# A change to a kernel

A Trainium2 kernel in raw Bass. Each change is traced through the code before it is run; then its result is given, and at the end why.

## The inputs

From the reference program:

~~~python
kernel_name = 'mk_gnn_preln_d1_gnn_r8_3d1fe4'
_drawn_inputs = setup_inputs
def setup_inputs(seed: int=0):
    np.random.seed(seed)
    _w = jnp.asarray
    def _rec_inputs():
        import jax
        import jax.numpy as jnp
        _gk = jax.random.key(seed)
        x = -0.0002117 + 1 * jax.random.normal(jax.random.fold_in(_gk, 1), (12500, 256), jnp.float32)
        src = jax.random.randint(jax.random.fold_in(_gk, 2), (200000,), 0, 12500, jnp.int32)
        dst = jax.random.randint(jax.random.fold_in(_gk, 3), (200000,), 0, 12500, jnp.int32)
        _o = jnp.argsort(dst, stable=True)
        src = src[_o]
        dst = dst[_o]
        return (x, src, dst)
    x, src, dst = _rec_inputs()
    def _L0_gnn_setup():
        import jax, jax.numpy as jnp
        import numpy as np
        N = 12500
        D = 256
        E = 37500
        BN_EPS = 1e-05
        def _batchnorm(x, gamma, beta):
            mean = jnp.mean(x, axis=0)
            var = jnp.var(x, axis=0)
            return (x - mean) * jax.lax.rsqrt(var + BN_EPS) * gamma + beta
        key = jax.random.key(seed)
        ks = jax.random.split(key, 8)
        h = jax.random.normal(ks[0], (N, D), dtype=jnp.float32)
        edge_index = jax.random.randint(ks[1], (2, E), 0, N, dtype=jnp.int64)
        W1 = jax.random.normal(ks[2], (D, 2 * D), dtype=jnp.float32) / np.sqrt(D)
        b1 = jnp.zeros((2 * D,), dtype=jnp.float32)
        g1 = jnp.ones((2 * D,), dtype=jnp.float32)
        bt1 = jnp.zeros((2 * D,), dtype=jnp.float32)
        W2 = jax.random.normal(ks[3], (2 * D, D), dtype=jnp.float32) / np.sqrt(2 * D)
        b2 = jnp.zeros((D,), dtype=jnp.float32)
        g2 = jnp.ones((D,), dtype=jnp.float32)
        bt2 = jnp.zeros((D,), dtype=jnp.float32)
        eps_gin = jnp.zeros((), dtype=jnp.float32)
        return {'h': h, 'edge_index': edge_index, 'W1': W1, 'b1': b1, 'g1': g1, 'bt1': bt1, 'W2': W2, 'b2': b2, 'g2': g2, 'bt2': bt2, 'eps_gin': eps_gin}
    _L0_gnn_all = _L0_gnn_setup()
    _L0_gnn_in = {k: v for k, v in _L0_gnn_all.items() if k in ('W1', 'b1', 'g1', 'bt1', 'W2', 'b2', 'g2', 'bt2', 'eps_gin')}
    del _L0_gnn_all
    return {'x': x, 'src': src, 'dst': dst, 'L0_gnn_W1': _L0_gnn_in['W1'], 'L0_gnn_b1': _L0_gnn_in['b1'], 'L0_gnn_g1': _L0_gnn_in['g1'], 'L0_gnn_bt1': _L0_gnn_in['bt1'], 'L0_gnn_W2': _L0_gnn_in['W2'], 'L0_gnn_b2': _L0_gnn_in['b2'], 'L0_gnn_g2': _L0_gnn_in['g2'], 'L0_gnn_bt2': _L0_gnn_in['bt2'], 'L0_gnn_eps_gin': _L0_gnn_in['eps_gin']}
def setup_inputs(seed=0):
    import zlib
    import numpy as np
    out = dict(_drawn_inputs(seed))
    spreads = {'L0_gnn_b1': (0.0, 0.8),
     'L0_gnn_g1': (1.0, 0.2),
     'L0_gnn_bt1': (0.0, 0.302),
     'L0_gnn_b2': (0.0, 0.8),
     'L0_gnn_g2': (1.0, 0.2),
     'L0_gnn_bt2': (0.0, 0.1)}
    factors = {}
    for name, (base, spread) in spreads.items():
        noise = np.random.default_rng([zlib.crc32(name.encode()), seed]).standard_normal(out[name].shape)
        drawn = base * np.exp(spread * noise) if base else spread * noise
        out[name] = jnp.asarray(drawn.astype(out[name].dtype))
    for name, factor in factors.items():
        out[name] = (out[name] * factor).astype(out[name].dtype)
    return out
~~~

## The kernel

This version passes the check below. Parts that the changes do not touch are left out, as marked.

~~~python
import concourse.bass as bass
from concourse import mybir
from contextlib import ExitStack
P = 128
D = 256
F = 512
# ... lines 7 to 12 stand in the diff
LN_EPS = BN_EPS = 1e-5
BANK = 512
Q = 4
QN = Q * P
XU = 8
XW = Q * D
X_FIRST = 7
X_EARLY = 16
def ceil(a, b):
    return -(-a // b)
def build(nc, x, src, dst, W1, b1, g1, bt1, W2, b2, g2, bt2, eps_gin, out):
    f32, i32 = mybir.dt.float32, mybir.dt.int32
    ALU = mybir.AluOpType
    ACT = mybir.ActivationFunctionType
    X = mybir.AxisListType.X
    N, E = x.shape[0], src.shape[0]
    NI = ceil(E, P * SLOTS)
# ... lines 30 to 38 stand in the diff
    REDGE = E % P
    NZ = NT * P + W
    GW = max(w for w in range(1, BANK + 1) if N % w == 0)
    NW = N // GW
# ... lines 43 to 70 stand in the diff
        tab_i = [work[:, n * EB * P:(n + 1) * EB * P].bitcast(i32).rearrange("p (b e) -> p b e", e=P) for n in (0, 1)]
        tab_f = [work[:, (2 + n) * EB * P:(3 + n) * EB * P].rearrange("p (b e) -> p b e", e=P) for n in (0, 1)]
        piece = [once[:, sum(ONCE[:n]):sum(ONCE[:n + 1])] for n in range(len(ONCE))]
        g_row, g_h = work[:, 0:D], work[:, D:2 * D]
        g_sel = work[:, 2 * D:2 * D + GW]
        g_iota = work[:, 1024:1024 + GW]
        g_dst = work[:, 1600:1601]
        g_stat, g_mv, g_nb = work[:, 1610:1616], work[:, 1620:1622], work[:, 1624:1625]
        g_idx = work[:, 1632:1633].bitcast(i32)
# ... lines 80 to 86 stand in the diff
        early_ = piece[0]
        first_i = early_[0:SLOTS, 0:P].bitcast(i32)
        first_f = early_[0:SLOTS, P:2 * P]
        row0 = early_[:, 2 * P:3 * P]
        base_f = early_[:, 384:384 + NG]
        sched = early_[:, 384 + NG:384 + 2 * NG].bitcast(i32)
        iota_w = sb("iota_w", [P, W])
        ident = sb("ident", [P, P])
        prm = early_[0:18, 384 + 2 * NG:384 + 2 * NG + P]
        prmT = sb("prmT", [P, 18])
        b1T, g1T, bt1T = prmT[:, 0:4], prmT[:, 4:8], prmT[:, 8:12]
        b2T, g2T, bt2T = prmT[:, 12:14], prmT[:, 14:16], prmT[:, 16:18]
        eps1 = sb("eps1", [P, 1])
# ... lines 100 to 102 left out
        st = sb("st", [P, 2, GT, 6])
        mv = sb("mv", [P, 2, GT, 2])
        nb = sb("nb", [P, 2, GT])
        xt = piece[5]
        xst = sb("xst", [P, 6])
# ... lines 108 to 119 stand in the diff
        mv1 = sb("mv1", [P, FB, 2])
        sc1 = sb("sc1", [P, FB])
        sh1 = sb("sh1", [P, FB])
        tmp1 = sb("tmp1", [P, FB])
        mv2 = sb("mv2", [P, DB, 2])
        sc2 = sb("sc2", [P, DB])
# ... lines 126 to 134 stand in the diff
        flag_ps = ps[0:1, 5, 0:P]
        g_ps = ps[:, 6:8, :]
        c_ps = [[ps[:, 2 * b + f, :] for f in range(DB)] for b in (0, 1)]
        o_ps = [ps[:, 4 + 2 * b:6 + 2 * b, :] for b in (0, 1)]
        s_ident, s_iota, s_pad, s_zero, s_w = (sem(n) for n in ("s_ident", "s_iota", "s_pad", "s_zero", "s_w"))
        s_apart = sem("s_apart")
        s_first, s_firstf, s_firstT = sem("s_first"), sem("s_firstf"), sem("s_firstT")
        s_tab = [sem("s_tab_src"), sem("s_tab_dst")]
        s_prm, s_par = sem("s_prm"), sem("s_par")
        s_tabf, s_tr, s_trc = ([sem(f"{a}_{b}") for b in ("src", "dst")] for a in ("s_tabf", "s_tr", "s_trc"))
        s_base, s_pre, s_flagT, s_flag = sem("s_base"), sem("s_pre"), sem("s_flagT"), sem("s_flag")
        s_gd, s_gi, s_gr, s_gs, s_gh, s_gm, s_gp, s_gv, s_gq, s_gend = (
            sem(n) for n in ("s_gd", "s_gi", "s_gr", "s_gs", "s_gh", "s_gm", "s_gp", "s_gv", "s_gq", "s_gend"))
        s_idx = sem("s_idx")
# ... lines 149 to 154 stand in the diff
        s_bn1, s_bn2, s_root1, s_root2 = sem("s_bn1"), sem("s_bn2"), sem("s_root1"), sem("s_root2")
        s_tin = [sem(f"s_tin{b}") for b in range(2)]
        s_u, s_c, s_y, s_yst = sem("s_u"), sem("s_c"), sem("s_y"), sem("s_yst")
        s_x = [sem(f"s_x{b}") for b in range(XU)]
        s_o = sem("s_o")
        s_rl, s_oT, s_sum = sem("s_rl"), sem("s_oT"), sem("s_sum")
# ... lines 161 to 170 left out
        def at_least(i, least):
            return not isinstance(i, int) or i >= least
# ... lines 173 to 178 left out
        def chunks(eng, un, n_full, body, tail):
            rounds = n_full // un
            def round_(r):
                for k in range(un):
                    body(r * un + k, k, r)
            if rounds:
                over(eng, 1, rounds, round_)
            for q in range(rounds * un, n_full):
                body(q, q % un, q // un)
            if TAILN:
                tail(n_full, n_full % un, n_full // un)
# ... lines 190 to 195 left out
        def _(sp):
            sp.dma_start(first_i, src[0:SLOTS * P].rearrange("(t e) -> t e", e=P)).then_inc(s_first, 16)
# ... lines 198 to 201 left out
            sp.wait_ge(s_pad, 2)
            for n, a in ((1, dst), (0, src)):
                at = FULLB * P * P
# ... lines 205 to 212 left out
            for a in (b1, g1, bt1, b2, g2, bt2):
                k = a.shape[0] // P
                sp.dma_start(prm[r:r + k, :], a.rearrange("(r c) -> r c", c=P)).then_inc(s_prm, 16)
                r += k
            sp.dma_start(eps1[:, :], eps_gin.partition_broadcast(P)).then_inc(s_prm, 16)
            sp.dma_start(W1s[:, :, :], W1.rearrange("(k p) n -> p k n", p=P)).then_inc(s_w, 16)
            sp.dma_start(W2s[:, :, :], W2.rearrange("(k p) n -> p k n", p=P)).then_inc(s_w, 16)
            def load_node_tile(c, n=P):
# ... lines 221 to 234 stand in the diff
                    sp.wait_ge(s_x[k], 16 * r)
                sp.dma_start(x_place(q, rows_),
# ... lines 237 to 262 stand in the diff
                    load_t(q, k, r)
# ... lines 264 to 270 stand in the diff
                            (at_tin, s_u, FB * (last[0] + 1)),
                            (at_u + 2, s_c, last[1] + 1),
                            (at_u, s_c, last[0] + 1)):
                for q in range(m, min(m + 2, NQF)):
                    sp.wait_ge(s, v)
                    load_x(q)
            if TAILN:
                sp.wait_ge(s_rl, DB)
                load_x(NQF, TAILN // 4)
        @block.gpsimd
        def _(pool):
            nc.gpsimd.memset(tab_i[0][:, EB - 1, :], 0).then_inc(s_pad, 1)
            nc.gpsimd.memset(tab_i[1][:, EB - 1, :], N).then_inc(s_pad, 1)
            nc.gpsimd.memset(ident[:, :], 0.0).then_inc(s_ident, 1)
# ... lines 285 to 291 stand in the diff
            nc.gpsimd.memset(aggT[:, :, 0:ZP], 0.0).then_inc(s_zero, 1)
            def gather(i):
                for j in range(GI):
                    g = i * GI + j
                    tiles = tiles_of(i, j)
                    if not tiles:
                        continue
                    if at_least(i, 1):
                        pool.wait_ge(s_h, g - GI + 1)
                    wait_apart(pool, s_idx, g + 1)
                    for k in range(tiles):
                        s = j * GT + k
                        nc.gpsimd.indirect_dma_start(
                            out=rows[:, s, :], out_offset=None, in_=x[:, :],
                            in_offset=bass.IndirectOffsetOnAxis(ap=idx[:, s:s + 1], axis=0)).then_inc(s_rows[j], 16)
# ... lines 307 to 328 left out
        def _(dve):
            V = nc.vector
            def partial_moments(rows_of, stats, s_stats):
                for r, o in zip(rows_of, stats):
                    last = V.bn_stats(o, r)
                last.then_inc(s_stats, 1)
            def moments(stats, mean_var, s_stats, s_mean, v):
                wait_apart(dve, s_stats, v)
                for o, m in zip(stats, mean_var):
                    last = V.bn_aggr(m, o)
# ... lines 339 to 345 left out
            def own(instruction):
                done[0] += 1
                instruction.then_inc(s_par, 1)
                dve.wait_ge(s_par, done[0])
# ... lines 350 to 358 left out
            V.tensor_copy(idx[:, :], misc_ps[:, 0:SLOTS]).then_inc(s_idx, GI)
# ... lines 360 to 365 left out
            for b in range(NTR):
                w = min(4, EB - 4 * b) * P
                dve.wait_ge(s_tr[1], b + 1)
                V.tensor_copy(dst_f[:, 4 * b * P:4 * b * P + w], tr_ps[1][b % 2][:, 0:w]).then_inc(s_trc[1], 1)
# ... lines 370 to 373 left out
            def mean_and_var(i, j):
                g, r = i * GI + j, j % 2
                if at_least(g, 2):
                    dve.wait_ge(s_h, g - 1)
                moments([st[:, r, k, :] for k in range(GT)], [mv[:, r, k, :] for k in range(GT)], s_bn, s_mv, g + 1)
            def scale(i, j):
                r = j % 2
# ... lines 381 to 386 stand in the diff
            def next_rows(i, j):
                V.tensor_copy(idx[:, j * GT:(j + 1) * GT],
                              src_i[:, bass.ds((i + 1) * SLOTS + j * GT, GT)]).then_inc(s_idx, 1)
            statistics(0, 0)
            mean_and_var(0, 0)
# ... lines 392 to 399 stand in the diff
            own(V.tensor_scalar(iota_w[:, :], iota_w[:, :], -HALF, None, ALU.add))
            selection(0, 0)
            statistics(0, 1)
            mean_and_var(0, 1)
            own(V.tensor_tensor(base_f, base_f, sched, ALU.subtract))
# ... lines 405 to 408 left out
            mean_and_var(0, 2)
            own(V.tensor_reduce(chk[:, 0:1], rel, X, ALU.max, apply_absolute_value=True))
            own(V.tensor_reduce(chk[:, 1:2], base_f, X, ALU.min))
            own(V.tensor_scalar(chk[:, 2:3], chk[:, 0:1], -1.0, 2 * HALF, ALU.mult, ALU.add))
# ... lines 413 to 419 stand in the diff
            dve.wait_ge(s_flagT, 2)
            own(V.tensor_reduce(flag_f[:, :], flag_ps, X, ALU.min))
            V.tensor_scalar(flag[:, :], flag_f[:, :], HALF, None, ALU.is_ge).then_inc(s_flag, 1)
            V.tensor_copy(prmT[:, :], prm_ps).then_inc(s_par, 1)
            V.tensor_scalar(eps1[:, :], eps1[:, :], 1.0, None, ALU.add).then_inc(s_par, 1)
            dve.wait_ge(s_par, done[0] + 2)
# ... lines 426 to 432 stand in the diff
            dve.wait_ge(s_zero, 6)
            dve.wait_ge(s_pre, 2)
            with dve.If(ok < 1):
                dve.wait_ge(s_iota, 3)
                V.memset(g_nb, 0.0).then_inc(s_gd, 1)
                with dve.Fori(0, TILES) as t:
                    own = t * (4 + 2 * NW) + 1
                    dve.wait_ge(s_gd, own)
                    V.tensor_copy(g_idx, src_i[:, bass.ds(t, 1)]).then_inc(s_gi, 1)
                    V.tensor_copy(g_dst, dst_f[:, bass.ds(t, 1)]).then_inc(s_gd, 1)
                    dve.wait_ge(s_gr, 16 * t + 16)
                    V.bn_stats(g_stat, g_row).then_inc(s_gd, 1)
                    wait_apart(dve, s_gd, own + 2)
# ... lines 446 to 448 left out
                    dve.wait_ge(s_gd, own + 3)
                    V.scalar_tensor_tensor(g_nb, g_mv[:, 0:1], -1.0, g_mv[:, 1:2], ALU.mult, ALU.mult).then_inc(s_gs, 1)
                    dve.wait_ge(s_gh, t + 1)
                    V.memset(g_nb, 0.0).then_inc(s_gd, 1)
                    with dve.Fori(0, NW) as w:
                        n = t * NW + w
                        dve.wait_ge(s_gd, own + 4 + 2 * w)
                        V.tensor_tensor(g_sel, g_iota, g_dst.to_broadcast([P, GW]), ALU.is_equal).then_inc(s_gm, 1)
                        dve.wait_ge(s_gm, n + 1)
                        V.tensor_scalar(g_dst, g_dst, float(-GW), None, ALU.add).then_inc(s_gd, 1)
                        dve.wait_ge(s_gp, n + 1)
                        z = aggT[:, :, bass.ds(w * GW, GW)]
                        V.tensor_tensor(z, z, g_ps[:, :, 0:GW], ALU.add).then_inc(s_gd, 1)
# ... lines 462 to 474 stand in the diff
            def mean_and_var_node_tile(c, n=P):
# ... lines 476 to 533 stand in the diff
                    last = V.bn_aggr(mean_var[:, f, :], stats_[:, f, :])
                last.then_inc(s_own, 1)
                dve.wait_ge(s_root, 1)
                V.reciprocal(tmp[:, :], tmp[:, :]).then_inc(s_own, 1)
                dve.wait_ge(s_own, 2)
                V.tensor_tensor(scale[:, :], tmp[:, :], gT, ALU.mult).then_inc(s_own, 1)
                dve.wait_ge(s_own, 3)
# ... lines 541 to 547 stand in the diff
                    y = aggT[:, f, bass.ds(q * QN, n)]
                    last = V.scalar_tensor_tensor(y, c_ps[k % 2][f][:, 0:n], b2T[:, f:f + 1], y, ALU.add, ALU.add)
                last.then_inc(s_y, 1)
                dve.wait_ge(s_y, q + 1)
                for f in range(DB):
                    last = V.bn_stats(st2[:, f, bass.ds(q * 6, 6)], aggT[:, f, bass.ds(q * QN, n)])
                last.then_inc(s_yst, 1)
            chunks(dve, 4, NQF, y_chunk, lambda q, k, r: y_chunk(q, k, r, TAILN))
            batch_norm(st2, mv2, g2T, bt2T, sc2, sh2, tmp2, DB, s_bn2, s_root2, s_yst, NQ)
            def residual(q, k, r, rows_=P):
                dve.wait_ge(s_x[k], 16 * r + 16)
                dve.wait_ge(s_oT, q + 1)
                V.tensor_tensor(x_place(q, rows_), o_ps[k % 2][0:rows_, :, :],
                                x_place(q, rows_), ALU.add).then_inc(s_sum, 1)
            chunks(dve, XU, NQF, residual, lambda q, k, r: residual(q, k, r, TAILN // 4))
        @block.scalar
        def _(act):
            S = nc.scalar
            act.preload_act_table(ACT.Sqrt)
            def zero_step(n):
                S.memzero(aggT[:, :, ZA[n]:ZA[n + 1]]).then_inc(s_zero, 1)
# ... lines 569 to 572 left out
            for b in range(NTR):
                w = min(4, EB - 4 * b) * P
                act.wait_ge(s_tr[0], b + 1)
                S.copy(src_i[:, 4 * b * P:4 * b * P + w], tr_ps[0][b % 2][:, 0:w]).then_inc(s_trc[0], 1)
            def root(i, j):
                act.wait_ge(s_mv, i * GI + j + 1)
                var = mv[:, j % 2, :, 1]
                S.activation(var, var, ACT.Sqrt, bias=LN_EPS).then_inc(s_sd, 1)
            def root_node_tile(c, n=P):
                act.wait_ge(s_xmv, c + 1)
                S.activation(xmv[0:n, 1:2], xmv[0:n, 1:2], ACT.Sqrt, bias=LN_EPS).then_inc(s_xsd, 1)
            def normalise(i, j):
                g, r = i * GI + j, j % 2
                act.wait_ge(s_st, g + 1)
                if at_least(g, 2):
                    act.wait_ge(s_agg, g - 1)
                for k in range(GT):
                    last = S.activation(hrow[:, r, k, :], rows[:, j * GT + k, :], ACT.Relu,
                                        bias=nb[:, r, k:k + 1], scale=mv[:, r, k, 1:2])
                last.then_inc(s_h, 1)
            def norm_node_tile(c, n=P):
                act.wait_ge(s_xst, c + 1)
# ... lines 595 to 612 stand in the diff
                    zero_step(2)
                normalise(0, j)
            act.wait_ge(s_flag, 1)
            ok = act.value_load(flag[0:1, 0:1], min_val=0, max_val=1)
            with act.If(ok < 1):
                with act.Fori(0, TILES) as t:
                    act.wait_ge(s_gv, t + 1)
                    S.activation(g_mv[:, 1:2], g_mv[:, 1:2], ACT.Sqrt, bias=LN_EPS).then_inc(s_gq, 1)
                    act.wait_ge(s_gs, t + 1)
                    S.activation(g_h, g_row, ACT.Relu, bias=g_nb, scale=g_mv[:, 1:2]).then_inc(s_gh, 1)
# ... lines 623 to 667 stand in the diff
                if at_least(q, 2):
                    act.wait_ge(s_oT, q - 1)
                for f in range(DB):
                    S.activation(rl[k % 2][:, f, 0:n], aggT[:, f, bass.ds(q * QN, n)], ACT.Relu,
                                 bias=sh2[:, f:f + 1], scale=sc2[:, f:f + 1]).then_inc(s_rl, 1)
            chunks(act, XU, NQF, relu2, lambda q, k, r: relu2(q, k, r, TAILN))
        @block.tensor
        def _(pe):
            T = nc.tensor
            pe.wait_ge(s_ident, 2)
            pe.wait_ge(s_firstf, 1)
            T.transpose(misc_ps[:, 0:SLOTS], first_f, ident[0:SLOTS, 0:SLOTS]).then_inc(s_firstT, 1)
            def table(n, banks):
                pe.wait_ge(s_tabf[n], 1)
                for b in banks:
                    if b >= 2:
                        pe.wait_ge(s_trc[n], b - 1)
                    for m in range(min(4, EB - 4 * b)):
                        last = T.transpose(tr_ps[n][b % 2][:, m * P:(m + 1) * P], tab_f[n][:, 4 * b + m, :],
                                           ident[:, :])
                    last.then_inc(s_tr[n], 1)
            table(1, range(NTR))
# ... lines 690 to 723 stand in the diff
            pe.wait_ge(s_prm, 16 * 7)
            T.transpose(prm_ps, prm[:, :], ident[0:18, 0:18]).then_inc(s_flagT, 1)
            pe.wait_ge(s_pre, 1)
            T.transpose(flag_ps, chk[:, 3:4], ident[:, :]).then_inc(s_flagT, 1)
            pe.wait_ge(s_flag, 1)
            ok = pe.value_load(flag[0:1, 0:1], min_val=0, max_val=1)
            with pe.If(ok < 1):
                with pe.Fori(0, TILES) as t:
                    wait_apart(pe, s_gh, t + 1)
                    with pe.Fori(0, NW) as w:
                        pe.wait_ge(s_gm, t * NW + w + 1)
                        for f in range(DB):
                            last = T.matmul(g_ps[:, f, 0:GW], g_h[:, f * P:(f + 1) * P], g_sel, start=True, stop=True)
# ... lines 737 to 770 stand in the diff
                    pe.wait_ge(s_y, q - 1)
                for m in range(DB):
                    for f in range(FB):
                        if m == 0:
                            pe.wait_ge(s_u, FB * q + f + 1)
                        last = T.matmul(c_ps[k % 2][m][:, 0:n], W2s[:, f, m * P:(m + 1) * P], u[:, k % 2, f, 0:n],
                                        start=f == 0, stop=f == FB - 1)
                last.then_inc(s_c, 1)
            chunks(pe, 4, NQF, times_W2, lambda q, k, r: times_W2(q, k, r, TAILN))
            keep_warm(16)
            def transpose_out(q, k, r, n=QN):
                if at_least(q, 2):
                    pe.wait_ge(s_sum, q - 1)
                for f in range(DB):
                    pe.wait_ge(s_rl, DB * q + f + 1)
                    for m in range(4):
                        at = (m % 2) * D + f * P
                        last = T.transpose(o_ps[k % 2][0:n // 4, m // 2, at:at + P],
                                           rl[k % 2][:, f, m:n:4], ident[:, :])
                last.then_inc(s_oT, 1)
# ... lines 791 to 809 left out
~~~

## The check

Each version is built for the chip and then run in the instruction-level simulator with its race detector on. The run must end, and the outputs must be finite and agree with the reference within bounds. A version can fail by a data race, a semaphore race, a deadlock, NaN or inf, wrong values, a read of memory that it has not written, or a refusal by the build. The simulator fills memory that was never written with NaN and refuses most reads of bytes that still belong to an earlier tile.

## Change 1, to the kernel above

~~~diff
--- before.py
+++ after.py
@@ -7,6 +7,8 @@
 DB, FB = D // P, F // P
 GT = 4
 GI = 4
+PG = 2
+WT = GT * GI // PG
 SLOTS = GT * GI
 W = 96
 HALF = (W - 1) / 2
@@ -30,9 +32,10 @@
     NT = ceil(N, P)
     assert NI == NT and NI >= 4 and N % 4 == 0 and NI * GI <= BANK
     LASTN = N - P * (NT - 1)
-    NG, NE = NI * GI, NI * SLOTS
+    NG, NE = NI * PG, NI * SLOTS
     TILES = ceil(E, P)
-    GROUPS = ceil(TILES, GT)
+    HALVES = ceil(TILES, GT)
+    assert ceil(TILES, WT) == NG and SLOTS - (NE - TILES) > WT
     EB = ceil(NE, P)
     FULLB = E // (P * P)
     RROWS = E // P - FULLB * P
@@ -43,28 +46,29 @@
     LAG = 2
     NQF, NQ = N // QN, ceil(N, QN)
     TAILN = N - NQF * QN
+    assert LAG == 2 and NT % Q == 2 and TAILN == P + LASTN
     ctx = ExitStack()
     with ctx:
         def sb(name, shape, dt=f32):
             return ctx.enter_context(nc.sbuf_tensor(name, shape, dt))
         def sem(name):
             return ctx.enter_context(nc.semaphore(name))
-        t_dram = nc.dram_tensor("t_T", (NT, P, FB * P), f32, kind="Internal").ap()
+        t_dram = nc.dram_tensor("t_T", (NQ, P, FB, QN), f32, kind="Internal").ap()
         aggT = sb("aggT", [P, DB, NZ])
-        n_st1, n_w1, n_sel, n_tb, n_zt = max(FB * NT * 6, 512 + 2 * NG), DB * F, 2 * GT * W, FB * P, DB * P
-        ONCE = [n_st1, n_w1, n_sel, n_tb, n_zt, D, D]
-        MAIN = [8192, sum(ONCE), 2 * EB * P + NE, (SLOTS + 2 * GT) * D]
+        n_early, n_w1, n_sel = max(FB * NQ * 6, 384 + 2 * NG + P), DB * F, 2 * GT * W
+        n_tb, n_zt = FB * QN, DB * QN
+        ONCE = [n_early, n_w1, n_sel, n_tb, n_zt, D, D, 2 * D]
+        MAIN = [X_FIRST * XW, sum(ONCE), 2 * EB * P + NE, (SLOTS + 2 * GT) * D]
         U_AT = X_EARLY * XW
         TIN_AT = U_AT + 2 * FB * QN
-        ST2_AT = TIN_AT + 2 * Q * FB * P
+        ST2_AT = TIN_AT + 2 * FB * QN
         assert TIN_AT >= sum(MAIN[:2])
         assert NQF * XW <= ST2_AT
         arena = sb("arena", [P, max(sum(MAIN), ST2_AT + DB * NQ * 6)])
         work, once, tables, ring = (arena[:, sum(MAIN[:n]):sum(MAIN[:n + 1])] for n in range(4))
-        LAST_AT = X_FIRST * XW
-        assert LAST_AT >= 4 * EB * P and LAST_AT + DB * P + FB * P <= 8192
+        assert MAIN[0] >= 4 * EB * P and (DB + FB) * TAILN <= EB * P
         u = arena[:, U_AT:TIN_AT].rearrange("p (b f n) -> p b f n", b=2, n=QN)
-        tin = arena[:, TIN_AT:ST2_AT].rearrange("p (b c f n) -> p b c f n", b=2, c=Q, n=P)
+        tin = arena[:, TIN_AT:ST2_AT].rearrange("p (b f n) -> p b f n", b=2, n=QN)
         st2 = arena[:, ST2_AT:ST2_AT + DB * NQ * 6].rearrange("p (f s) -> p f s", f=DB)
         rows = ring[:, 0:SLOTS * D].rearrange("p (s d) -> p s d", d=D)
         hrow = ring[:, SLOTS * D:].rearrange("p (b s d) -> p b s d", b=2, d=D)
@@ -80,7 +84,7 @@
         src_i = tables[:, 0:EB * P].bitcast(i32)
         dst_f = tables[:, EB * P:2 * EB * P]
         rel = tables[:, 2 * EB * P:2 * EB * P + NE]
-        rel_g = rel.rearrange("p (g k) -> p g k", k=GT)
+        rel_g = rel.rearrange("p (g k) -> p g k", k=WT)
         idx = sb("idx", [P, SLOTS], i32)
         base_i = sb("base_i", [1, NG], i32)
         sel = piece[2].rearrange("p (b k w) -> p b k w", b=2, w=W)
@@ -108,12 +112,14 @@
         xmv = sb("xmv", [P, 2])
         xnb = sb("xnb", [P, 1])
         hx = piece[6]
-        zt = [a.rearrange("p (f n) -> p f n", n=P) for a in (piece[4], work[:, LAST_AT:LAST_AT + n_zt])]
-        tb = [a.rearrange("p (f n) -> p f n", n=P) for a in
-              (piece[3], work[:, LAST_AT + n_zt:LAST_AT + n_zt + n_tb])]
+        zt = piece[4].rearrange("p (f n) -> p f n", n=QN)
+        tb = piece[3].rearrange("p (f n) -> p f n", n=QN)
+        zt_last = tables[:, 0:DB * TAILN].rearrange("p (f n) -> p f n", n=TAILN)
+        tb_last = tables[:, DB * TAILN:(DB + FB) * TAILN].rearrange("p (f n) -> p f n", n=TAILN)
+        win_sb = [piece[7][0:W, b * D:(b + 1) * D] for b in (0, 1)]
         W1s = piece[1].rearrange("p (k n) -> p k n", n=F)
         W2s = sb("W2s", [P, FB, D])
-        st1 = piece[0][:, 0:FB * NT * 6].rearrange("p (f s) -> p f s", f=FB)
+        st1 = piece[0][:, 0:FB * NQ * 6].rearrange("p (f s) -> p f s", f=FB)
         x_tail = aggT[:, :, 0:QN]
         rl = [W2s.rearrange("p f d -> p (f d)").rearrange("p (f n) -> p f n", n=QN),
               sb("rl_odd", [P, DB, QN])]
@@ -126,9 +132,10 @@
         sh2 = sb("sh2", [P, DB])
         tmp2 = sb("tmp2", [P, DB])
         ps = ctx.enter_context(nc.psum_tensor("ps", [P, 8, BANK], f32))
-        agg_ps = [ps[:, b, 0:DB * W].rearrange("p (f w) -> p f w", w=W) for b in (0, 1)]
-        hT_ps = [ps[:, b, 0:D].rearrange("p (f n) -> p f n", n=P) for b in (2, 5, 6)]
-        t_ps = [ps[:, b, :].rearrange("p (f n) -> p f n", n=P) for b in (3, 4)]
+        win_ps = [ps[0:W, b, 0:D] for b in (0, 1)]
+        winT_ps = ps[:, 2, 0:DB * W].rearrange("p (f w) -> p f w", w=W)
+        hT_ps, hT_last = (ps[:, b, 0:D].rearrange("p (f n) -> p f n", n=P) for b in (3, 0))
+        t_ps = [ps[:, 4 + m, :] for m in range(FB)]
         tr_ps = [[ps[:, 2 + b, :] for b in (0, 1)], [ps[:, 4 + b, :] for b in (0, 1)]]
         misc_ps = ps[:, 6, :]
         prm_ps = ps[:, 7, 0:18]
@@ -149,6 +156,7 @@
         s_rows = [sem(f"s_rows{j}") for j in range(GI)]
         s_bn, s_mv, s_sd, s_rstd, s_st, s_h, s_sel, s_agg, s_add = (
             sem(n) for n in ("s_bn", "s_mv", "s_sd", "s_rstd", "s_st", "s_h", "s_sel", "s_agg", "s_add"))
+        s_ev, s_wT = sem("s_ev"), sem("s_wT")
         s_xt, s_xbn, s_xmv, s_xsd, s_xrs, s_xst, s_hx, s_hT, s_hTc, s_zt, s_t, s_tb, s_tst, s_td = (
             sem(n) for n in ("s_xt", "s_xbn", "s_xmv", "s_xsd", "s_xrs", "s_xst", "s_hx", "s_hT", "s_hTc", "s_zt",
                              "s_t", "s_tb", "s_tst", "s_td"))
@@ -221,14 +229,12 @@
                 if at_least(c, 1):
                     sp.wait_ge(s_hx, c)
                 sp.dma_start(xt[0:n, :], x[bass.ds(c * P, n), :]).then_inc(s_xt, 16)
-            def store_tT(c, b=0):
-                sp.wait_ge(s_tb, c + 1)
-                sp.dma_start(t_dram[bass.ds(c, 1), :, :].rearrange("c p f -> (c p) f"),
-                             tb[b].rearrange("p f n -> p (f n)")).then_inc(s_td, 16)
-            def node_tiles(c):
-                load_node_tile(c + 1)
-                if at_least(c, 1):
-                    store_tT(c - 1)
+            def store_t(q):
+                sp.wait_ge(s_tb, FB * (q + 1))
+                if q < NQF:
+                    sp.dma_start(t_dram[q, :, :, :], tb[:, :, :]).then_inc(s_td, 16)
+                else:
+                    sp.dma_start(t_dram[q, :, :, 0:TAILN], tb_last[:, :, :]).then_inc(s_td, 16)
             def load_x(q, rows_=P):
                 k, r = q % XU, q // XU
                 if r:
@@ -237,26 +243,27 @@
                              x[q * QN:q * QN + rows_ * 4, :].rearrange("(p b k) d -> p b (k d)", b=2, k=2)
                              ).then_inc(s_x[k], 16)
             load_node_tile(0)
-            for c in range(NT - 2):
-                node_tiles(c)
+            for c in range(1, NT - 1):
+                load_node_tile(c)
+                if c >= Q + LAG and c % Q == LAG:
+                    store_t((c - Q - LAG) // Q)
             load_node_tile(NT - 1, LASTN)
             for q in range(min(X_FIRST, NQF)):
                 load_x(q)
-            store_tT(NT - 3)
-            def load_t(q, k, r, tiles=Q):
+            def load_t(q, k, r, n=QN):
                 if at_least(q, 2):
                     sp.wait_ge(s_u, FB * (q - 1))
-                sp.dma_start(tin[:, k % 2, 0:tiles, :, :].rearrange("p c f n -> p c (f n)"),
-                             t_dram[bass.ds(q * Q, tiles), :, :].rearrange("c p f -> p c f")
+                sp.dma_start(tin[:, k % 2, :, 0:n],
+                             t_dram[bass.ds(q, 1), :, :, 0:n].rearrange("c p f n -> p (c f) n")
                              ).then_inc(s_tin[k % 2], 16)
-            sp.wait_ge(s_agg, GROUPS)
-            sp.wait_ge(s_td, 16 * (NT - 2))
+            sp.wait_ge(s_agg, HALVES)
+            sp.wait_ge(s_td, 16 * (NQF - 1))
             ahead = min(2, NQF - 1)
             for q in range(ahead):
                 load_t(q, q, 0)
-            store_tT(NT - 2)
-            store_tT(NT - 1, 1)
-            sp.wait_ge(s_td, 16 * NT)
+            store_t(NQF - 1)
+            store_t(NQF)
+            sp.wait_ge(s_td, 16 * NQ)
             sp.wait_ge(s_bn1, 5)
             def load_both(q, k, r):
                 if at_least(q, ahead):
@@ -264,7 +271,7 @@
                 if isinstance(q, int):
                     for m in range(X_FIRST + 2 * q, min(X_FIRST + 2 * q + 2, X_EARLY, NQF)):
                         load_x(m)
-            chunks(sp, 8, NQF, load_both, lambda q, k, r: load_t(q, k, r, ceil(TAILN, P)))
+            chunks(sp, 8, NQF, load_both, lambda q, k, r: load_t(q, k, r, TAILN))
             last = [NQ - 1 - (NQ - 1 - b) % 2 for b in (0, 1)]
             at_u, at_tin = U_AT // XW, TIN_AT // XW
             for m, s, v in ((at_tin + 2, s_u, FB * (last[1] + 1)),
@@ -285,7 +292,7 @@
             pool.wait_ge(s_ident, 1)
             nc.gpsimd.affine_select(out=ident[:, :], in_=ident[:, :], compare_op=ALU.not_equal, fill=1.0, base=0,
                                     pattern=[[-1, P]], channel_multiplier=1).then_inc(s_ident, 1)
-            nc.gpsimd.iota(sched, pattern=[[P, NI], [0, GI]], base=P * (1 - LAG),
+            nc.gpsimd.iota(sched, pattern=[[P, NI], [0, PG]], base=P * (1 - LAG),
                            channel_multiplier=0).then_inc(s_iota, 1)
             nc.gpsimd.iota(iota_w[:, :], pattern=[[1, W]], base=0, channel_multiplier=0,
                            allow_small_or_imprecise_dtypes=True).then_inc(s_iota, 1)
@@ -381,6 +388,8 @@
                 scale_and_shift(mv[:, r, :, 0], mv[:, r, :, 1], nb[:, r, :], s_sd, s_rstd, s_st, i * GI + j + 1)
             def selection(i, j):
                 g = i * GI + j
+                if g >= 2:
+                    dve.wait_ge(s_agg, g - 1)
                 V.tensor_tensor(sel[:, j % 2, :, :],
                                 rel[:, bass.ds(g * GT, GT)].unsqueeze(2).to_broadcast([P, GT, W]),
                                 iota_w[:, :].unsqueeze(1).to_broadcast([P, GT, W]), ALU.is_equal).then_inc(s_sel, 1)
@@ -392,8 +401,8 @@
             dve.wait_ge(s_base, 1)
             own(V.tensor_scalar(base_f, misc_ps[:, 0:NG], HALF, None, ALU.add))
             dve.wait_ge(s_iota, 2)
-            own(V.tensor_tensor(rel_g, dst_f[:, 0:NE].rearrange("p (g k) -> p g k", k=GT),
-                                base_f.unsqueeze(2).to_broadcast([P, NG, GT]), ALU.subtract))
+            own(V.tensor_tensor(rel_g, dst_f[:, 0:NE].rearrange("p (g k) -> p g k", k=WT),
+                                base_f.unsqueeze(2).to_broadcast([P, NG, WT]), ALU.subtract))
             scale(0, 0)
             dve.wait_ge(s_trc[0], NTR)
             next_rows(0, 0)
@@ -413,7 +422,6 @@
             V.tensor_reduce(chk[:, 3:4], chk[:, 1:3], X, ALU.min).then_inc(s_pre, 1)
             scale(0, 2)
             next_rows(0, 2)
-            dve.wait_ge(s_agg, 1)
             selection(0, 2)
             statistics(0, 3)
             mean_and_var(0, 3)
@@ -426,7 +434,6 @@
             scale(0, 3)
             next_rows(0, 3)
             V.tensor_copy(base_i[:, :], misc_ps[0:1, 0:NG]).then_inc(s_pre, 1)
-            dve.wait_ge(s_agg, 2)
             selection(0, 3)
             dve.wait_ge(s_flag, 1)
             ok = dve.value_load(flag[0:1, 0:1], min_val=0, max_val=1)
@@ -462,13 +469,13 @@
                 V.memset(base_i[:, :], NT * P).then_inc(s_gend, 1)
                 dve.wait_ge(s_gend, 1)
                 dve.wait_ge(s_gd, TILES * (4 + 2 * NW) + 1)
-            def add_window(g, r):
-                at = dve.value_load(base_i[0:1, bass.ds(g, 1)], min_val=0, max_val=NT * P)
-                dve.wait_ge(s_agg, g + 1)
-                if at_least(g, 1):
-                    dve.wait_ge(s_add, g)
+            def add_window(w):
+                at = dve.value_load(base_i[0:1, w:w + 1], min_val=0, max_val=NT * P)
+                dve.wait_ge(s_wT, w + 1)
+                if w >= 1:
+                    dve.wait_ge(s_add, w)
                 z = aggT[:, :, bass.ds(at, W)]
-                V.tensor_tensor(z, z, agg_ps[r], ALU.add).then_inc(s_add, 1)
+                V.tensor_tensor(z, z, winT_ps, ALU.add).then_inc(s_add, 1)
             def statistics_node_tile(c, n=P):
                 dve.wait_ge(s_xt, 16 * c + 16)
                 partial_moments([xt[0:n, :]], [xst[0:n, :]], s_xbn)
@@ -476,58 +483,59 @@
                 moments([xst[0:n, :]], [xmv[0:n, :]], s_xbn, s_xmv, c + 1)
             def scale_node_tile(c, n=P):
                 scale_and_shift(xmv[0:n, 0:1], xmv[0:n, 1:2], xnb[0:n, :], s_xsd, s_xrs, s_xst, c + 1)
-            def z_tile(c, added, n=P, b=0, hb=0):
+            def z_tile(c, added, n=P):
                 dve.wait_ge(s_hT, c + 1)
                 dve.wait_ge(s_add, added)
-                if at_least(c, 1) and b == 0:
-                    dve.wait_ge(s_t, c)
-                V.scalar_tensor_tensor(zt[b][:, :, 0:n], hT_ps[hb][:, :, 0:n], eps1[:, 0:1],
-                                       aggT[:, :, bass.ds(c * P, n)], ALU.mult, ALU.add).then_inc(s_zt, 1)
-            def t_stats(c, n=P, b=0):
-                dve.wait_ge(s_tb, c + 1)
-                for f in range(FB):
-                    last = V.bn_stats(st1[:, f, bass.ds(c * 6, 6)], tb[b][:, f, 0:n])
-                last.then_inc(s_tst, 1)
+                if c % Q == 0 and Q <= c < NQF * Q:
+                    dve.wait_ge(s_t, FB * (c // Q))
+                at = (c % Q) * P
+                z, hT = zt if c < NQF * Q else zt_last, hT_ps if c < NT - 1 else hT_last
+                V.scalar_tensor_tensor(z[:, :, at:at + n], hT[:, :, 0:n], eps1[:, 0:1],
+                                       aggT[:, :, c * P:c * P + n], ALU.mult, ALU.add).then_inc(s_zt, 1)
+            def t_stats(q, m):
+                dve.wait_ge(s_tb, FB * q + m + 1)
+                t = tb if q < NQF else tb_last
+                V.bn_stats(st1[:, m, q * 6:q * 6 + 6], t[:, m, :]).then_inc(s_tst, 1)
             def iteration(i):
                 a, c = i - LAG + 1, i - LAG
+                q = (i - LAG) // Q - 1
                 for j in range(GI):
                     if not tiles_of(i, j):
                         continue
                     statistics(i, j)
-                    if at_least(a, 0) and j == 0:
+                    if j == 0:
                         statistics_node_tile(a)
-                    add_window(i * GI + j - 2, j % 2)
                     mean_and_var(i, j)
-                    if at_least(a, 0) and j == 0:
+                    if j == 0:
                         mean_and_var_node_tile(a)
                     selection(i, j)
-                    if not isinstance(i, int) or i < NI - 1:
+                    if i < NI - 1:
                         next_rows(i, j)
-                    if at_least(c, 1) and j == 1:
-                        t_stats(c - 1)
                     scale(i, j)
-                    if at_least(a, 0) and j == 0:
+                    if j == 0:
                         scale_node_tile(a)
-                    if at_least(c, 0) and j == 1:
-                        z_tile(c, i * GI)
-            add_window(0, 0)
-            add_window(1, 1)
-            iteration(1)
-            iteration(2)
-            for i in range(LAG + 1, NI - 1):
+                    if j == 1:
+                        add_window(PG * i - 1)
+                        if c >= 0:
+                            z_tile(c, PG * i)
+                    if j == 3:
+                        add_window(PG * i)
+                    if q >= 0 and c % Q == 0:
+                        for m in ((0,), (1, 2), (3,), ())[j]:
+                            t_stats(q, m)
+            add_window(0)
+            for i in range(1, NI):
                 iteration(i)
-            iteration(NI - 1)
             statistics_node_tile(NT - 1, LASTN)
             mean_and_var_node_tile(NT - 1, LASTN)
-            V.memset(tb[1], 0.0)
-            add_window(GROUPS - 2, GROUPS % 2)
+            add_window(NG - 2)
             scale_node_tile(NT - 1, LASTN)
-            add_window(GROUPS - 1, (GROUPS - 1) % 2)
-            z_tile(NT - 2, GROUPS, P, 0, 1)
-            t_stats(NT - 3)
-            z_tile(NT - 1, GROUPS, LASTN, 1, 2)
-            t_stats(NT - 2)
-            t_stats(NT - 1, LASTN, 1)
+            add_window(NG - 1)
+            z_tile(NT - 2, NG)
+            z_tile(NT - 1, NG, LASTN)
+            for q in (NQF - 1, NQF):
+                for m in range(FB):
+                    t_stats(q, m)
             def batch_norm(stats_, mean_var, gT, btT, scale, shift, tmp, blocks, s_own, s_root, s_stats, v):
                 dve.wait_ge(s_stats, v)
                 for f in range(blocks):
@@ -541,7 +549,7 @@
                 V.tensor_tensor(tmp[:, :], mean_var[:, :, 0], scale[:, :], ALU.mult).then_inc(s_own, 1)
                 dve.wait_ge(s_own, 4)
                 V.tensor_tensor(shift[:, :], btT, tmp[:, :], ALU.subtract).then_inc(s_own, 1)
-            batch_norm(st1, mv1, g1T, bt1T, sc1, sh1, tmp1, FB, s_bn1, s_root1, s_tst, NT)
+            batch_norm(st1, mv1, g1T, bt1T, sc1, sh1, tmp1, FB, s_bn1, s_root1, s_tst, FB * NQ)
             def y_chunk(q, k, r, n=QN):
                 dve.wait_ge(s_c, q + 1)
                 for f in range(DB):
@@ -595,18 +603,24 @@
                 if at_least(c, 1):
                     act.wait_ge(s_hT, c)
                 S.activation(hx[0:n, :], xt[0:n, :], ACT.Relu, bias=xnb[0:n, :], scale=xmv[0:n, 1:2]).then_inc(s_hx, 1)
-            def keep_hT(c, n=P, hb=0):
+            def keep_hT(c, n=P):
                 act.wait_ge(s_zt, c + 1)
-                S.copy(aggT[:, :, bass.ds(c * P, n)], hT_ps[hb][:, :, 0:n]).then_inc(s_hTc, 1)
-            def t_and_b1(c, n=P, b=0):
-                act.wait_ge(s_t, c + 1)
-                if at_least(c, 1) and b == 0:
-                    act.wait_ge(s_td, 16 * c)
-                    act.wait_ge(s_tst, c)
-                for f in range(FB):
-                    last = S.activation(tb[b][:, f, 0:n], t_ps[b][:, f, 0:n], ACT.Identity, bias=b1T[:, f:f + 1],
-                                        scale=1.0)
-                last.then_inc(s_tb, 1)
+                hT = hT_ps if c < NT - 1 else hT_last
+                S.copy(aggT[:, :, c * P:c * P + n], hT[:, :, 0:n]).then_inc(s_hTc, 1)
+            def keep_window(w):
+                act.wait_ge(s_agg, min(GI // PG * (w + 1), HALVES))
+                if w >= 2:
+                    act.wait_ge(s_wT, w - 1)
+                S.copy(win_sb[w % 2], win_ps[w % 2]).then_inc(s_ev, 1)
+            def t_and_b1(q, m):
+                act.wait_ge(s_t, FB * q + m + 1)
+                if 1 <= q < NQF:
+                    if m == 0:
+                        act.wait_ge(s_td, 16 * q)
+                    act.wait_ge(s_tst, FB * (q - 1) + m + 1)
+                t, n = (tb, QN) if q < NQF else (tb_last, TAILN)
+                S.activation(t[:, m, :], t_ps[m][:, 0:n], ACT.Identity, bias=b1T[:, m:m + 1], scale=1.0
+                             ).then_inc(s_tb, 1)
             for j in range(GI):
                 root(0, j)
                 if j == 2:
@@ -623,45 +637,52 @@
                 act.wait_ge(s_gend, 1)
             def iteration(i):
                 a, c = i - LAG + 1, i - LAG
+                q = (i - LAG) // Q - 1
                 for j in range(GI):
                     if not tiles_of(i, j):
                         continue
                     root(i, j)
-                    if at_least(a, 0) and j == 0:
+                    if j == 0:
                         root_node_tile(a)
                     normalise(i, j)
-                    if at_least(a, 0) and j == 0:
+                    if j == 0:
                         norm_node_tile(a)
-                    if at_least(c, 0) and j == 2:
-                        keep_hT(c)
-                if isinstance(i, int) and i == NI - 1:
-                    root_node_tile(NT - 1, LASTN)
-                    norm_node_tile(NT - 1, LASTN)
-                if at_least(c, 0):
-                    t_and_b1(c)
-            iteration(1)
-            iteration(2)
-            for i in range(LAG + 1, NI - 1):
+                        keep_window(PG * i - 1)
+                    if q >= 0 and c % Q == 0:
+                        for m in ((1, 2), (3,), (), ())[j]:
+                            t_and_b1(q, m)
+                    if j == 2:
+                        if c >= 0:
+                            keep_hT(c)
+                        keep_window(PG * i)
+                    if j == 3 and c >= 0 and c % Q == Q - 1:
+                        t_and_b1(c // Q, 0)
+            keep_window(0)
+            for i in range(1, NI):
                 iteration(i)
-            iteration(NI - 1)
-            keep_hT(NT - 2, P, 1)
-            keep_hT(NT - 1, LASTN, 2)
-            t_and_b1(NT - 2)
-            t_and_b1(NT - 1, LASTN, 1)
+            keep_window(NG - 1)
+            root_node_tile(NT - 1, LASTN)
+            norm_node_tile(NT - 1, LASTN)
+            t_and_b1(NQF - 1, 0)
+            keep_hT(NT - 2)
+            keep_hT(NT - 1, LASTN)
+            for m in range(1, FB):
+                t_and_b1(NQF - 1, m)
+            for m in range(FB):
+                t_and_b1(NQF, m)
             def batch_root(mean_var, tmp, s_own, s_root):
                 act.wait_ge(s_own, 1)
                 S.activation(tmp[:, :], mean_var[:, :, 1], ACT.Sqrt, bias=BN_EPS).then_inc(s_root, 1)
             batch_root(mv1, tmp1, s_bn1, s_root1)
             act.wait_ge(s_bn1, 5)
-            def relu1(q, k, r, tiles=Q):
+            def relu1(q, k, r, n=QN):
                 act.wait_ge(s_tin[k % 2], 32 * r + 16 * (k // 2) + 16)
                 if at_least(q, 2):
                     act.wait_ge(s_c, q - 1)
                 for f in range(FB):
-                    S.activation(u[:, k % 2, f, 0:tiles * P].rearrange("p (c n) -> p c n", n=P),
-                                 tin[:, k % 2, 0:tiles, f, :], ACT.Relu, bias=sh1[:, f:f + 1],
+                    S.activation(u[:, k % 2, f, 0:n], tin[:, k % 2, f, 0:n], ACT.Relu, bias=sh1[:, f:f + 1],
                                  scale=sc1[:, f:f + 1]).then_inc(s_u, 1)
-            chunks(act, 4, NQF, relu1, lambda q, k, r: relu1(q, k, r, ceil(TAILN, P)))
+            chunks(act, 4, NQF, relu1, lambda q, k, r: relu1(q, k, r, TAILN))
             batch_root(mv2, tmp2, s_bn2, s_root2)
             act.wait_ge(s_bn2, 5)
             def relu2(q, k, r, n=QN):
@@ -690,34 +711,43 @@
             table(0, range(1))
             pe.wait_ge(s_trc[1], NTR)
             pe.wait_ge(s_par, 2)
-            T.matmul(misc_ps[:, 0:NG], row0, dst_f[:, 0:NE:GT], start=True, stop=True).then_inc(s_base, 1)
+            T.matmul(misc_ps[:, 0:NG], row0, dst_f[:, 0:NE:WT], start=True, stop=True).then_inc(s_base, 1)
             table(0, range(1, NTR))
             def aggregate(i, j):
-                g, r = i * GI + j, j % 2
+                g, w, r = i * GI + j, i * PG + j // 2, j % 2
+                if r == 0 and w >= 2:
+                    pe.wait_ge(s_ev, w - 1)
+                pe.wait_ge(s_sel, g + 1)
                 pe.wait_ge(s_h, g + 1)
-                pe.wait_ge(s_sel, g + 1)
-                if at_least(g, 2):
-                    pe.wait_ge(s_add, g - 1)
+                ends = r == 1 or g == HALVES - 1
+                for k in range(GT):
+                    last = T.matmul(win_ps[w % 2], sel[:, r, k, :], hrow[:, r, k, :],
+                                    start=r == 0 and k == 0, stop=ends and k == GT - 1)
+                last.then_inc(s_agg, 1)
+            def transpose_window(w):
+                pe.wait_ge(s_ev, w + 1)
+                if w >= 1:
+                    pe.wait_ge(s_add, w)
                 for f in range(DB):
-                    for k in range(GT):
-                        last = T.matmul(agg_ps[r][:, f, :], hrow[:, r, k, f * P:(f + 1) * P], sel[:, r, k, :],
-                                        start=k == 0, stop=k == GT - 1)
-                last.then_inc(s_agg, 1)
-            def transpose_h(c, n=P, hb=0):
+                    last = T.transpose(winT_ps[:, f, :], win_sb[w % 2][:, f * P:(f + 1) * P], ident[0:W, 0:W])
+                last.then_inc(s_wT, 1)
+            def transpose_h(c, n=P):
                 pe.wait_ge(s_hx, c + 1)
-                if at_least(c, 1) and hb == 0:
+                if 1 <= c < NT - 1:
                     pe.wait_ge(s_hTc, c)
+                hT = hT_ps if c < NT - 1 else hT_last
                 for f in range(DB):
-                    last = T.transpose(hT_ps[hb][:, f, 0:n], hx[0:n, f * P:(f + 1) * P], ident[0:n, 0:n])
+                    last = T.transpose(hT[:, f, 0:n], hx[0:n, f * P:(f + 1) * P], ident[0:n, 0:n])
                 last.then_inc(s_hT, 1)
-            def times_W1(c, n=P, b=0):
-                pe.wait_ge(s_zt, c + 1)
-                if at_least(c, 1) and b == 0:
-                    pe.wait_ge(s_tb, c)
-                for m in range(FB):
-                    for k in range(DB):
-                        last = T.matmul(t_ps[b][:, m, 0:n], W1s[:, k, m * P:(m + 1) * P], zt[b][:, k, 0:n],
-                                        start=k == 0, stop=k == DB - 1)
+            def times_W1(q, m):
+                if m == 0:
+                    pe.wait_ge(s_zt, min(Q * (q + 1), NT))
+                if q >= 1:
+                    pe.wait_ge(s_tb, FB * (q - 1) + m + 1)
+                z, n = (zt, QN) if q < NQF else (zt_last, TAILN)
+                for k in range(DB):
+                    last = T.matmul(t_ps[m][:, 0:n], W1s[:, k, m * P:(m + 1) * P], z[:, k, :],
+                                    start=k == 0, stop=k == DB - 1)
                 last.then_inc(s_t, 1)
             aggregate(0, 0)
             aggregate(0, 1)
@@ -737,34 +767,39 @@
                         last.then_inc(s_gp, 1)
                 pe.wait_ge(s_gend, 1)
             def iteration(i):
-                a, c = i - LAG + 1, i - LAG
+                c = i - LAG
                 for j in range(GI):
                     if not tiles_of(i, j):
                         continue
-                    last = isinstance(i, int) and i == NI - 1
-                    if at_least(c, 0) and j == 0:
+                    if c >= 0 and j == 0:
                         transpose_h(c)
-                    if last and j == 1:
-                        times_W1(c)
                     aggregate(i, j)
-                    if last and j == 1:
-                        transpose_h(NT - 2, P, 1)
-                    if at_least(c, 0) and j == 1 and not last:
-                        times_W1(c)
+                    if j == 0:
+                        transpose_window(PG * i - 1)
+                        if c >= Q and c % Q == 0:
+                            times_W1(c // Q - 1, 3)
+                    if j == 2:
+                        transpose_window(PG * i)
+                    if c >= 0 and c % Q == Q - 1 and i < NI - 1:
+                        for m in ((), (), (0,), (1, 2))[j]:
+                            times_W1(c // Q, m)
             pe.wait_ge(s_w, 32)
             aggregate(0, 2)
+            transpose_window(0)
             aggregate(0, 3)
-            iteration(1)
-            iteration(2)
-            for i in range(LAG + 1, NI - 1):
+            for i in range(1, NI):
                 iteration(i)
-            iteration(NI - 1)
-            transpose_h(NT - 1, LASTN, 2)
-            times_W1(NT - 2)
-            times_W1(NT - 1, LASTN, 1)
+            transpose_h(NT - 2)
+            times_W1(NQF - 1, 0)
+            transpose_window(NG - 1)
+            transpose_h(NT - 1, LASTN)
+            for m in range(1, FB):
+                times_W1(NQF - 1, m)
+            for m in range(FB):
+                times_W1(NQF, m)
             def keep_warm(n):
                 for _ in range(n):
-                    T.matmul(ps[:, 7, 0:P], ident[:, :], ident[:, :], start=True, stop=True)
+                    T.matmul(ps[:, 1, 0:P], ident[:, :], ident[:, :], start=True, stop=True)
             keep_warm(26)
             def times_W2(q, k, r, n=QN):
                 if at_least(q, 2):
~~~

### Trace

1. The diff, hunk by hunk.
- `PG`, `WT`: window of 8 tiles, two per iteration; `NG` becomes 196, `HALVES` 391.
- Arena: `n_early`, larger `n_tb`/`n_zt`, a new 512-column `piece[7]`, `t_dram` in chunk form, `work` cut to 7168.
- Views: `zt_last`/`tb_last` in `tables`, `win_sb`, `st1` for `NQ` chunks.
- PSUM: `win_ps` banks 0, 1; `winT_ps` 2; `hT_ps` 3; `hT_last` 0; `t_ps` 4 to 7.
- New `s_ev`, `s_wT`; `s_t`, `s_tb`, `s_tst` count per (q, m).
- SP: `store_t`, `load_t` by chunk. Pool: `sched` of 196.
- DVE: the wait inside `selection`, `add_window(w)`, `z_tile`, `t_stats(q, m)`.
- ACT: `keep_window`, `t_and_b1(q, m)`. PE: `aggregate` with swapped operands, `transpose_window`, `times_W1(q, m)`.
- `keep_warm` moves from bank 7 to bank 1.

2. Constants. E = 200000 gives NI = 98, TILES = 1563, ceil(1563/8) = 196 = NG; 16 - 5 = 11 > 8. N = 12500 gives NT = 98, LASTN = 84, NQF = 24, TAILN = 212 = 128 + 84, and 98 % 4 = 2. Every assert holds. `(DB + FB) * TAILN` = 1272, below 1664.

3. Space. ONCE = 904+1024+768+2048+1024+256+256+512 = 6792. MAIN = 7168+6792+4896+6144 = 25000 columns, now the arena's size, against an arena of 24876 before: 496 bytes more. `base_i` shrinks from 392 to 196 words, 784 bytes less. The total goes down by 288 bytes, apart from any rounding, so it fits where the passing code did.

4. Does `tables` still hold live data when `zt_last` lands there? It covers columns 0 to 423 of `src_i`. The last reader is `next_rows` on DVE, skipped at i = 97, and `z_tile(96)` waits for `s_add` 196, which DVE's own `add_window(195)` raises after it. `tb_last` is written by ACT only after `s_t`, which follows `s_zt`. `load_x` over those bytes comes after `s_bn1` 5 and `s_td` 400. Closed.

5. Window pipeline. w = 0: `aggregate(0,0)`, `(0,1)` raise `s_agg` to 2; `keep_window(0)` waits 2; `transpose_window(0)` waits `s_ev` 1; `add_window(0)` waits `s_wT` 1. Middle, w = 10 (i = 5, j = 0, 1): PE waits `s_ev` 9, so window 8 has left bank 0; ACT waits `s_agg` 22 and `s_wT` 9; the transpose waits `s_ev` 11 and `s_add` 10. Last, w = 195: only g = 390 exists, `ends` is true there, and ACT waits min(392, 391) = 391. `start` is set once per bank and window, so no open group is cleared. Reuse of `win_ps`, `win_sb` and `winT_ps` is covered.

6. Can engines wait in a ring? At iteration i, `selection(i,0)` needs `s_agg` 4i - 1, from the preceding iteration. `keep_window(2i-1)` needs 4i, from the preceding iteration's j = 3. `aggregate(i,2)` needs `s_ev` 2i - 1, met at the preceding j = 2. `z_tile(c)` waits `s_add` 2i, issued just before it. At i = 97, j = 3 has no tiles, and window 194 is added after the loop. No ring appears.

7. Ordering of adds and node tiles. `sched` is 128(i - 1). After windows 0..2i-1, later bases are at least 128(i - 1), which is beyond tile i - 2. Eight tiles are 1024 sorted edges over about 64 nodes, inside W = 96. Closed.

8. t chunks. q = 0: `z_tile(3)` at i = 5 gives `s_zt` 4; `times_W1(0,0)` follows at j = 2, and m = 3 at i = 6, j = 0. `z_tile(4)` waits `s_t` 4. `t_and_b1(1,0)` waits `s_td` 16 and `s_tst` 1. SP stores q = 0 after loading node tile 6. Loop stores reach q = 22 at c = 94, and SP then waits 16 * 23. The last two chunks use `t_ps[m]` after `s_tb` 4*23+m+1. The DRAM tail writes and reads exactly 0:212.

9. `hT_last` in bank 0: window 194 also sat there, but PE passed `s_ev` 196 in `transpose_window(195)` before `transpose_h(97)`. Ordered.

10. `keep_warm` writes `ps[:, 1, 0:P]`. First call, `keep_warm(26)`: bank 1 last held window 195, and ACT's read is finished at `s_ev` 196, already waited by PE. At this call `times_W2` has not begun. Safe; bank 7 would now have been `t_ps[3]`, which ACT may still read.

11. Second call, `keep_warm(16)`, after `chunks(pe, 4, NQF, times_W2, ...)`. Who owns bank 1 then? `c_ps = [[ps[:, 2 * b + f, :] for f in range(DB)] for b in (0, 1)]`, so `c_ps[0][1]` is bank 1. The tail trip is `tail(24, 0, 6)`: q = 24, k = 0, `c_ps[0]`, banks 0 and 1, columns 0:212. Its last matmul raises `s_c` to 25.

12. The reader is `y_chunk(24, 0, 6, 212)`: `dve.wait_ge(s_c, q + 1)` waits 25, then f = 0 reads bank 0 and f = 1 reads `c_ps[0][1][:, 0:212]`. It raises `s_y` to 25 afterwards. Does PE wait for that before `keep_warm(16)`? The highest wait on `s_y` in `times_W2` is q - 1 = 23, which covers chunks 0 to 22. Between `last.then_inc(s_c, 1)` and the dummy matmuls stands no wait, and `transpose_out`'s waits come after them.

13. So sixteen matmuls with `start=True` write columns 0:128 of bank 1, on all partitions, while DVE is due to read those words for chunk 24. Per the Trainium skill's PSUM page, TensorE writing and VectorE reading one bank and quadrant together is not arbitrated: it raises a collision, and reads return wrong data. The engine page has matmuls in program order, so the dummies follow `s_c` 25 directly, with the DVE read released by that same increment. In the old text the dummies touched bank 7, which `c_ps` does not include.

14. Weighing. The windows, arena overlays and t chunks close. The unordered PE write against the DVE read of bank 1 is present on every schedule. Wrong values would follow as a consequence, but the unordered access comes first. Forecast: a data race at `keep_warm(16)`.

Verdict before the run: it fails with a data race (chance of passing: 4 in 100).

### Result

The version failed with a data race.

~~~text
PsumBankConflict: PSUM bank conflict (core 0): DVE READ(ps) and the earlier PE WRITE(ps) both use PSUM bank 1, partitions 0-31, and nothing orders them: the earlier instruction is PE instruction #2618 and engine DVE is only synchronized with PE instructions through #2608.
Prior Instruction I-28301 :  PE Matmult out=[dt.float32@ps_set+512:[[4096, 128], [1, 128]]] in=[dt.float32@ident_set:[[128, 128], [1, 128]], dt.float32@ident_set:[[128, 128], [1, 128]]] start_tensor_calc=True stop_tensor_calc=True tile_size=(128, 128) tile_position=(0, 0) 
Current Instruction I-18824 : DVE TensorScalarPtr out=[dt.float32@aggT_set+24928:[[25280, 128], [1, 212]]] in=[dt.float32@ps_set+512:[[4096, 128], [1, 212]], dt.float32@prmT_set+13:[[18, 128], [1, 1]], dt.float32@aggT_set+24928:[[25280, 128], [1, 212]]] op0=AluOpType.add reverse0=False op1=AluOpType.add reverse1=False apply_transpose=False is_tensor_scalar_addr=False is_scalar_tensor_tensor=True is_tensor_tensor_scan=False negate_second_output=False  update:S[s_y]++1
~~~

## Trying a fix

Steps 11 to 13 found this: `ps+512` is bank 1, `aggT+24928` is `y_chunk` 24 at f = 1, and PE #2618 lies past #2608, DVE's last synchronized PE instruction. The second `keep_warm` needs a bank outside `c_ps`; the first can keep bank 1.

~~~diff
--- before.py
+++ after.py
@@ -798,8 +798,8 @@
             for m in range(FB):
                 times_W1(NQF, m)
-            def keep_warm(n):
+            def keep_warm(n, bank):
                 for _ in range(n):
-                    T.matmul(ps[:, 1, 0:P], ident[:, :], ident[:, :], start=True, stop=True)
-            keep_warm(26)
+                    T.matmul(ps[:, bank, 0:P], ident[:, :], ident[:, :], start=True, stop=True)
+            keep_warm(26, 1)
             def times_W2(q, k, r, n=QN):
                 if at_least(q, 2):
@@ -813,5 +813,5 @@
                 last.then_inc(s_c, 1)
             chunks(pe, 4, NQF, times_W2, lambda q, k, r: times_W2(q, k, r, TAILN))
-            keep_warm(16)
+            keep_warm(16, 7)
             def transpose_out(q, k, r, n=QN):
                 if at_least(q, 2):
~~~

The second call writes bank 7, outside `c_ps`. ACT's last read of `t_ps[3]` precedes `s_tb` 100, then `s_tst` 100, `s_bn1` 5 and the `s_u` counts on which `times_W2` waits. The next use, `o_ps[1]`, is written by PE itself. The first call stays in bank 1, behind `s_ev` 196. No count or space changes. The remaining risk is a wrong value, or a race in the output phase that the stop hid. Chance of passing: 92 in 100.

The patched version passed the check.

The pass confirms that the bank-1 race is gone and that nothing it hid fails the check; the patched version was not run on a chip. The patch cures the fault by moving the second dummy run off `c_ps`, adds no wait and keeps the windows, overlays and t chunks. It gives up only the shared dummy bank. No other place needs mending. A bank outside `c_ps` is not the only cure: a wait of PE for `s_y` 25 before the second call would also order its writes to bank 1 after DVE's read. That was not run.

## Why change 1 failed

The deciding rule is in the message and in the Trainium skill's PSUM page: nothing may leave two engines unordered on one bank and quadrant. By that page a chip would be harmed where they overlap: a `PSUM_COLLISION` error and wrong data read. That chip outcome is not run.

Before the change the dummies wrote `ps[:, 7, 0:P]`, which `c_ps` does not contain.

The trace in hindsight. The forecast of the failure was right, by the right cause; steps 11 to 13 decided it.

Step 6 is false: "`aggregate(i,2)` needs `s_ev` 2i - 1, met at the preceding j = 2". There w = 2i + 1, so `pe.wait_ge(s_ev, w - 1)` needs 2i, raised by `keep_window(2i-1)` at j = 0 of the same iteration. `transpose_window(2i-1)` has already waited for it, so no ring follows.

Step 8 is false: "The last two chunks use `t_ps[m]` after `s_tb` 4*23+m+1". That holds for q = 24; q = 23 waits 4*22+m+1.

The patched version keeps the windows, overlays and t chunks unchanged, so its pass supports their closing under the check.

To carry over. When PSUM banks are reassigned, check each call of a helper that writes a fixed bank against that bank's owner at that point, including the tail chunk whose last reader the producer does not await.
